# A change to a kernel

A Trainium2 kernel in raw Bass. Each change is traced through the code before it is run; then its result is given, and at the end why.

## The inputs

From the reference program:

~~~python
kernel_name = 'mk_xattn_ffn_d4_seqx_r8_7ae67a'
~~~

The reference program's inputs, by name, type and shape:

~~~text
x: float32 [8, 256, 128]
ctx_1024: float32 [8, 256, 128]
fside_BxSxS2_0: float32 [8, 256, 256]
mask_BxSxS2_bk0: bool [8, 256, 256]
mask_Bx1xSxS2_ik1: int32 [8, 1, 256, 256]
mask_Bx1xSxS2_if1: int32 [8, 1, 256, 256]
L0_xattn_position_bias: float32 [16, 256, 256]
L0_xattn_Wq: float32 [1024, 128]
L0_xattn_Wk: float32 [1024, 128]
L0_xattn_Wv: float32 [1024, 128]
L0_xattn_Wo: float32 [128, 1024]
L0_ffn_keys: float32 [16, 128]
L0_ffn_w1: float32 [16, 512, 128]
L0_ffn_b1: float32 [16, 512]
L0_ffn_w2: float32 [16, 128, 512]
L0_ffn_b2: float32 [16, 128]
L0_ffn_rw: float32 [16, 128]
L0_ffn_rb: float32 [16]
L1_xattn_Wq: float32 [128, 128]
L1_xattn_bq: float32 [128]
L1_xattn_Wk: float32 [128, 128]
L1_xattn_bk: float32 [128]
L1_xattn_Wv: float32 [128, 128]
L1_xattn_bv: float32 [128]
L1_xattn_Wo: float32 [128, 128]
L1_xattn_bo: float32 [128]
L1_ffn_gate_w: float32 [8, 128]
L1_ffn_lb_bias: float32 [8]
L1_ffn_expert_gate_w: float32 [8, 64, 128]
L1_ffn_expert_up_w: float32 [8, 64, 128]
L1_ffn_expert_down_w: float32 [8, 128, 64]
L1_ffn_shared_gate_w: float32 [128, 128]
L1_ffn_shared_up_w: float32 [128, 128]
L1_ffn_shared_down_w: float32 [128, 128]
L2_ffn_gate_w: float32 [16, 128]
L2_ffn_w1: float32 [16, 64, 128]
L2_ffn_w2: float32 [16, 128, 64]
L2_ffn_sfc1: float32 [256, 128]
L2_ffn_sfc2: float32 [256, 128]
L2_ffn_sfc3: float32 [128, 256]
L3_xattn_Wq: float32 [128, 128]
L3_xattn_bq: float32 [128]
L3_xattn_Wk: float32 [128, 128]
L3_xattn_bk: float32 [128]
L3_xattn_Wv: float32 [128, 128]
L3_xattn_bv: float32 [128]
L3_xattn_Wo: float32 [128, 128]
L3_xattn_bo: float32 [128]
L3_ffn_fast_b: float32 [16, 16]
L3_ffn_w_fc: float32 [512, 128]
L3_ffn_w_proj: float32 [128, 512]
L3_ffn_u: float32 [512, 16]
L3_ffn_v: float32 [16, 128]
L3_ffn_gate: float32 []
~~~

## The kernel

This version passes the check below. Parts that the changes do not touch are left out, as marked.

~~~python
from contextlib import ExitStack
from itertools import product
import numpy as np
import concourse.bass as bass
from concourse import mybir
F32 = mybir.dt.float32
F16 = mybir.dt.float16
BF16 = mybir.dt.bfloat16
I32 = mybir.dt.int32
U32 = mybir.dt.uint32
U8 = mybir.dt.uint8
ALU = mybir.AluOpType
ACT = mybir.ActivationFunctionType
AX = mybir.AxisListType
P = 128
B = 8
S = 256
SB = S // P
D = 128
TILES = B * SB
CHUNK = 512
CT = CHUNK // P
CHUNKS = B * S // CHUNK
H = 16
HG = 4
GROUPS = H // HG
DH0 = 64
DH = D // H
PAIRS = H // 2
# ... lines 30 to 34 left out
BIG = 1e30
# ... lines 36 to 39 left out
def shape_constants():
# ... lines 41 to 56 left out
    row = p % 32
    split = np.stack([-(row // 8 >= 2).astype(float), -(row // 8 % 2 == 1).astype(float)], 1)
    causal = (np.arange(P // 2)[None, :] >= p[:, None] % (P // 2)).astype(float)
    own = (p[:, None] // DH % HG == np.arange(HG)[None, :]).astype(float)
    block = (p[:, None] // DH == p[None, :] // DH).astype(float)
    expert = (np.arange(EMAX)[:, None, None] == 2 * np.arange(EMAX // 2)[None, :, None] + p[None, None, :] // 64)
    rows_of = np.stack([64 * (np.arange(HG) % 2) + 32 * (np.arange(HG) // 2), 32 * np.arange(HG)])
    drop = -((p[None, :, None] >= rows_of[:, None, :]) & (p[None, :, None] < rows_of[:, None, :] + 3)).astype(float)
    drop = np.broadcast_to(drop.transpose(1, 0, 2)[:, :, :, None], (P, 2, HG, P)).reshape(P, 2 * HG, P)
# ... lines 66 to 98 left out
def build(nc, io, out, upto=99):
    ctx = ExitStack()
    with ctx:
        def sem(name):
            return ctx.enter_context(nc.semaphore(name))
        psum = ctx.enter_context(nc.psum_tensor("bank", [P, 8 * 512], F32))
        bank = [psum[:, k * 512:(k + 1) * 512] for k in range(8)]
        width = 53100
        sbuf = ctx.enter_context(nc.sbuf_tensor("sbuf", [P, width], F32))
        top = [0]
        def take(shape, dt=F32):
            n = int(np.prod(shape))
            words = -(-n * mybir.dt.size(dt) // 32) * 8
            assert top[0] + words <= width, (top[0], words)
            flat = sbuf[:, top[0]:top[0] + words]
            top[0] += words
            flat = (flat if dt == F32 else flat.bitcast(dt))[:, 0:n]
            if len(shape) == 2:
                flat = flat.rearrange("p (a b) -> p a b", b=shape[1])
            if len(shape) == 3:
                flat = flat.rearrange("p (a b c) -> p a b c", b=shape[1], c=shape[2])
            return flat
# ... lines 121 to 123 left out
        eye16 = take([P], BF16)
        ones = take([P])
        drop = take([2 * HG, P], BF16)
# ... lines 127 to 129 left out
        drop32 = take([2 * HG, P])
        top[0] = 36800
        far = {}
        for name, shape in (
            ("keys_t", [EMAX]), ("rw_t", [EMAX]), ("rb", [EMAX]), ("b2", [D]), ("at", [EMAX]),
            ("wq1", [HG, P]), ("wk1", [HG, P]), ("wv1", [D]), ("wo1", [D]), ("bq1", [HG]), ("bk1", [HG]),
# ... lines 136 to 138 left out
            ("wq3", [HG, P]), ("wk3", [HG, P]), ("wv3", [D]), ("wo3", [D]), ("bq3", [HG]), ("bk3", [HG]),
            ("bv3", [D]), ("bo3", [D]),
            ("w_fc", [4, D]), ("w_proj", [F0]), ("u_t", [F0]), ("v", [D]), ("fast_b", [16]), ("gate", [1]),
            ("causal", [P // 2]), ("own", [HG]), ("block", [P]), ("turn", [4 * SB * D]),
# ... lines 143 to 169 left out
        def start_vector(v):
# ... lines 171 to 174 left out
            v.tensor_copy(eye16, eye).then_inc(eyes_ready, 1)
# ... lines 176 to 273 left out
        def gate(layer):
# ... lines 275 to 290 left out
            def vector(v):
# ... lines 292 to 328 left out
                else:
# ... lines 330 to 332 left out
                    c.step(v.tensor_reduce(wsum, w, AX.X, ALU.add)).settle()
# ... lines 334 to 348 left out
                if layer == 1:
                    v.tensor_reduce(sums[:, 0:E], G.rearrange("p t e -> p e t"), AX.X, ALU.add)
                    v.tensor_reduce(sums[:, E:2 * E], C.rearrange("p t e -> p e t"), AX.X, ALU.add).then_inc(g_ready, 2)
# ... lines 352 to 411 left out
        NP = H // 2
# ... lines 413 to 417 left out
        def plan(first, last, jobs):
            project_at, out_at = PROJECT_AT[jobs], OUT_AT[jobs]
            for n in range(NP):
                ahead = divmod(n + SCORES_AHEAD, NP)
# ... lines 422 to 428 left out
                if n >= 1 or not first:
                    yield "high", *((0, n - 1) if n else (-1, NP - 1))
                if n >= MIX_BEHIND:
                    yield "mix", 0, n - MIX_BEHIND
                elif not first:
                    yield "mix", -1, NP + n - MIX_BEHIND
# ... lines 435 to 459 left out
        def close(jobs):
            yield "high", 0, NP - 1
            for n in range(NP - MIX_BEHIND, NP):
# ... lines 463 to 483 left out
        def attention(layer, need_t):
# ... lines 485 to 487 left out
            s = {k: sem(L + k) for k in (
# ... lines 489 to 492 left out
                "maxed",
# ... lines 494 to 518 left out
            HW = 2 * S
# ... lines 520 to 524 left out
            row_max = take([2, SB, HG])
            parts = take([SB, P], BF16)
            part_of = parts.rearrange("p m (j r) -> p m j r", r=P // HG)
            shift = take([2, S], BF16)
            if wide:
                wq, wk0, wv, wo = take([1024]), take([1024]), take([1024]), take([PAIRS, D])
                bias_t = take([H, 2 * S])
                bias_q = take([H, 2 * S], BF16)
# ... lines 533 to 537 left out
                add_q = [take([2 * S], BF16) for _ in range(2)]
            else:
# ... lines 540 to 547 left out
                bqs = take([HG])
                if layer == 1:
# ... lines 550 to 553 left out
                    add_q = [take([2 * S], BF16) for _ in range(2)]
# ... lines 555 to 560 left out
            S_BANK, W_BANK, O_BANK, PR, TR = (0, 1), (2, 3), (4, 5), 6, 7
            s_pair = psum[:, 512 * S_BANK[0]:512 * S_BANK[0] + 2 * HW]
            w_pair = psum[:, 512 * W_BANK[0]:512 * W_BANK[0] + 2 * HW]
            JOBS = 12 if wide else 5
            QK_JOBS = 8 if wide else 4
            AHEAD = 0 if wide else 1
            def pair_no(q, n):
                return q.b * NP + n
            def heads_of(n):
                if wide:
                    return [(2 * n + c, slice(64 * c, 64 * c + 64), 2 * (n % 2) + c) for c in range(2)]
                return [(2 * n + c, slice(32 * j, 32 * j + 32), HG + j) for c, j in enumerate((2 * (n % 2), 2 * (n % 2) + 1))]
# ... lines 573 to 612 left out
            def sync(sp):
# ... lines 614 to 639 left out
                if wide:
                    for g in range(GROUPS):
                        sp.dma_start(bias_t[:, HG * g:HG * g + HG, :], io["bias0_t"][:, HG * g:HG * g + HG, :])\
# ... lines 643 to 651 left out
            def pool(g):
                if wide:
                    for k in range(GROUPS):
                        g.dma_start(bias_q[:, HG * k:HG * k + HG, :], io["bias0_q"][:, HG * k:HG * k + HG, :])\
# ... lines 656 to 668 left out
                def low(g_, q, n):
                    g_.wait_ge(s["highs"], pair_no(q, n) + 1)
                    for c in range(2):
                        cols = slice(c * HW, (c + 1) * HW)
                        g_.tensor_tensor(p_low[:, n % PROBS, cols], exps[:, n % EXPS, cols], p_high[:, n % PROBS, cols],
# ... lines 674 to 678 left out
            def tensor(pe):
# ... lines 680 to 710 left out
                def scores(pe, q, n):
                    wait(pe, s["maxed"], pair_no(q, n))
# ... lines 713 to 716 left out
                    for m in range(SB):
                        for c, (h, rows, _) in enumerate(heads_of(n)):
                            o = bank[S_BANK[c]][:, m * S:(m + 1) * S]
# ... lines 720 to 723 left out
                            last = pe.matmul(o, lhs, rhs, start=m == 0, stop=m == 1 and not masked, skip_group_check=True)
                    if masked:
# ... lines 726 to 729 left out
                        for c, (h, _, _) in enumerate(heads_of(n)):
                            sc = bank[S_BANK[c]]
                            if wide:
                                pe.matmul(sc[:, :], eye16, bias_q[:, h, :], start=False, stop=False, skip_group_check=True)
                            last = pe.matmul(sc[:, :], eye16, add_q[q.p], start=False, stop=True, skip_group_check=True)
                    last.then_inc(s["scored"], 1)
                def maxima(pe, q, g):
# ... lines 737 to 740 left out
                    for m in range(SB):
                        last = pe.transpose(to[:, m * P:(m + 1) * P], parts[:, m, :], eye16)
                    last.then_inc(s["turned"], 1)
                def weigh(pe, q, n):
# ... lines 745 to 747 left out
                    if wide:
                        for c in range(2):
                            pe.matmul(bank[W_BANK[c]][:, :], eye16, add_t[q.p], start=True, stop=False, skip_group_check=True)
                    if n % 2 == 0:
                        pe.wait_ge(s["shifts"], group(q, n // 2) + 1)
                    for c, (_, rows, at) in enumerate(heads_of(n)):
                        sh = shift[rows, (n // 2) % 2, :].unsqueeze(1).to_broadcast([rows.stop - rows.start, SB, S])
                        pe.matmul(bank[W_BANK[c]][:, :], drop[rows, at, :], sh, start=not wide, stop=False, skip_group_check=True)
                    if wide and n % 2 == 0:
                        pe.wait_ge(s["halved"], q.b * JOBS + n + 2)
                    for m in range(SB):
                        for k, (a, b_) in enumerate(((kh, qh), (kl, qh), (kh, ql)) if wide else ((ks, qs),)):
                            for c, (_, rows, _) in enumerate(heads_of(n)):
                                t = n if wide else n // 2
                                last = pe.matmul(bank[W_BANK[c]][:, m * S:(m + 1) * S], a[q.p][rows, t, m * P:(m + 1) * P],
                                                 b_[q.p][rows, t, :], start=False, stop=m == 1 and k == (2 if wide else 0),
                                                 skip_group_check=True)
                    last.then_inc(s["weighed"], 1)
                def mix(pe, q, n):
# ... lines 767 to 773 left out
                    for c, (h, _, _) in enumerate(heads_of(n)):
# ... lines 775 to 777 left out
                        for m in range(SB):
                            at = (c * SB + m) * VS if wide else (m * H + h) * VS
                            for t in range(SB):
                                keys = slice(c * HW + t * S + m * P, c * HW + t * S + (m + 1) * P)
                                for k, (a, b_) in enumerate(((p_high, vh), (p_high, vl), (p_low, vh))):
                                    last = pe.matmul(o[:, at:at + VS], a[:, n % PROBS, keys], b_[:, t, :],
                                                     start=first and m == 0 and t == 0 and k == 0, stop=t == 1 and k == 2,
                                                     skip_group_check=True)
# ... lines 786 to 811 left out
            def scalar(act):
# ... lines 813 to 815 left out
                def project(act, q, k):
# ... lines 817 to 820 left out
                    if wide or k >= QK_JOBS:
                        if k == 0:
                            wait(act, s["weighed"], q.b * NP - NP)
                        if k == QK_JOBS:
                            act.wait_ge(s["vready"], 4)
                            wait(act, s["mixed"], q.b * NP - NP)
# ... lines 827 to 872 left out
            def vector(v):
# ... lines 874 to 884 left out
                def masks(v, q, k):
                    if not masked:
                        return
                    to = (add_q, add_t)[k][q.p]
                    if wide:
                        v.wait_ge(mask_in[q.p], q.i * 32 + 32)
                        if k == 1:
                            wait(v, s["weighed"], q.b * NP - NP)
                        last = v.tensor_scalar(to, raw[q.p][:, 1 - k, :], 0.0, -BIG, ALU.is_equal, ALU.mult)
                    else:
                        v.wait_ge(mask_in[q.p], q.i * 64 + 64)
                        wait(v, s["masks"], q.b * 2 + k)
                        if k == 0:
                            wait(v, s["scored"], q.b * NP - NP)
                        c.step(v.tensor_scalar(low, raw_m[:, 1 - k, :], 0.0, -BIG, ALU.is_equal, ALU.mult)).settle()
                        last = v.tensor_tensor(to, low, raw_b[:, 1 - k, :], ALU.add)
                    last.then_inc(s["masks"], 1)
                def split_(v, q, k):
# ... lines 903 to 910 left out
                    if k == 0:
                        wait(v, s["weighed"], q.b * NP - NP)
# ... lines 913 to 916 left out
                def scores(v, q, n):
                    v.wait_ge(s["scored"], pair_no(q, n) + 1)
                    at = slice(n % 2, HG, 2) if wide else slice(2 * (n % 2), 2 * (n % 2) + 2)
                    v.tensor_reduce(row_max[:, (n // 2) % 2, :, at].rearrange("p m j -> p j m"),
                                    s_pair.rearrange("p (j m c) -> p j m c", j=2, c=S), AX.X, ALU.max).then_inc(s["maxed"], 1)
                def cut(v, q, g):
                    v.wait_ge(s["maxed"], group(q, g) * 2 + 2)
                    if not (isinstance(q.b, int) and q.b == g == 0):
                        v.wait_ge(s["turned"], 1 + (tr_job("maxima", q, g - 1) if g else tr_job("maxima", q.move(-1), GROUPS - 1)))
                    rm = row_max[:, g % 2, :, :]
# ... lines 927 to 946 left out
                def mix(v, q, n):
# ... lines 948 to 954 left out
                    c.step(v.tensor_scalar(rd, o[:, :, :, hd], 1 / BIG, None, ALU.max)).settle()
# ... lines 956 to 959 left out
                def gather(v, q, _):
                    if wide:
                        return
                    v.wait_ge(s["mixed"], q.b * NP + NP)
# ... lines 964 to 985 left out
        def narrow_attention(layer, normed):
            masked = layer == 1
            L = f"n{layer}_"
            s = {k: sem(L + k) for k in (
# ... lines 990 to 994 left out
                "maxed",
# ... lines 996 to 1012 left out
            HW = 2 * S
            JOBS, QK = 5, 4
            PER_BATCH, AHEAD = PAIRS, 3
            EXPS = 4
            S_BANK, W_BANK, O_BANK, PR, TR = (0, 1), (2, 3), (4, 5), 6, 7
            s_pair, w_pair = psum[:, 0:2 * HW], psum[:, 2 * HW:4 * HW]
# ... lines 1019 to 1024 left out
            VW = GROUPS * (HG * 32 + DH)
# ... lines 1026 to 1029 left out
            row_max = take([2, SB, HG])
# ... lines 1031 to 1035 left out
            bqs = take([HG])
            if masked:
# ... lines 1038 to 1041 left out
                add_q = [take([HW], BF16) for _ in range(2)]
# ... lines 1043 to 1047 left out
            def rows_of(n):
                return [slice(32 * j, 32 * j + 32) for j in (2 * (n % 2), 2 * (n % 2) + 1)]
# ... lines 1050 to 1083 left out
            def tensor(pe):
# ... lines 1085 to 1109 left out
                def scores(u):
                    b, n = divmod(u, PER_BATCH)
                    wait(pe, s["maxed"], u)
                    if n % 4 == 0:
                        pe.wait_ge(s["halved"], b * QK + n // 2 + 2)
                    for m in range(SB):
                        for c, rows in enumerate(rows_of(n)):
                            last = pe.matmul(bank[S_BANK[c]][:, m * S:(m + 1) * S], qs[b % 2][rows, n // 2, m * P:(m + 1) * P],
                                             ks[b % 2][rows, n // 2, :], start=m == 0, stop=m == 1 and not masked,
                                             skip_group_check=True)
                    if masked:
                        if n == 0:
                            pe.wait_ge(s["masks"], 2 * b + 1)
                        for c in range(2):
                            last = pe.matmul(bank[S_BANK[c]][:, :], eye16, add_q[b % 2], start=False, stop=True,
                                             skip_group_check=True)
                    last.then_inc(s["scored"], 1)
                def maxima(Q):
# ... lines 1128 to 1130 left out
                    for m in range(SB):
                        last = pe.transpose(to[:, m * P:(m + 1) * P], parts[:, m, :], eye16)
                    last.then_inc(s["turned"], 1)
                def weigh(u):
# ... lines 1135 to 1138 left out
                    for c, rows in enumerate(rows_of(n)):
                        sh = shift[rows, (u // 2) % 2, :].unsqueeze(1).to_broadcast([32, SB, S])
                        pe.matmul(bank[W_BANK[c]][:, :], drop[rows, HG + rows.start // 32, :], sh, start=True, stop=False,
                                  skip_group_check=True)
                    for m in range(SB):
                        for c, rows in enumerate(rows_of(n)):
                            last = pe.matmul(bank[W_BANK[c]][:, m * S:(m + 1) * S], ks[b % 2][rows, n // 2, m * P:(m + 1) * P],
                                             qs[b % 2][rows, n // 2, :], start=False, stop=m == 1, skip_group_check=True)
                    last.then_inc(s["weighed"], 1)
                def mix(Q, part):
# ... lines 1149 to 1154 left out
                    for m in range(SB):
                        for j in range(HG):
                            at = g * HG * 32 + 32 * j
                            lhs = tens[:, g, :] if part else val[b % 2][:, m, at:at + 32]
                            at = (j % 2) * HW + m * S
                            last = pe.matmul(bank[O_BANK[b % 2]][32 * j:32 * j + 32, part * S:part * S + S], lhs,
                                             exps[:, (2 * Q + j // 2) % EXPS, at:at + S], start=g == part == m == 0,
                                             stop=g == GROUPS - 1 and m == SB - 1, skip_group_check=True)
# ... lines 1163 to 1196 left out
            def scalar(act):
                act.wait_ge(far_in, 16 * FAR_LOADS)
                act.wait_ge(s["ready"], 4)
                def project(b, k):
# ... lines 1201 to 1209 left out
                    else:
                        wait(act, s["mixed"], 2 * GROUPS * (b - 1))
                        for t in range(SB):
                            last = act.activation(
                                val[b % 2][:, t, :].rearrange("p (g c) -> p g c", g=GROUPS)[:, :, 0:HG * 32]
                                .rearrange("p g (j c) -> p g j c", c=32)[:, :, :, 0:DH],
                                src[:, t * D:(t + 1) * D].rearrange("p (g j d) -> p g j d", j=HG, d=DH), ACT.Copy)
# ... lines 1217 to 1239 left out
            def vector(v):
# ... lines 1241 to 1249 left out
                def masks(b, k):
# ... lines 1251 to 1253 left out
                    to = (add_q, add_t)[k][b % 2]
                    c.step(v.tensor_scalar(low, raw_m[:, 1 - k, :], 0.0, -BIG, ALU.is_equal, ALU.mult)).settle()
                    v.tensor_tensor(to, low, raw_b[:, 1 - k, :], ALU.add).then_inc(s["masks"], 1)
                def scores(u):
                    v.wait_ge(s["scored"], u + 1)
                    at = slice(2 * (u % 2), 2 * (u % 2) + 2)
                    v.tensor_reduce(row_max[:, (u // 2) % 2, :, at].rearrange("p m j -> p j m"),
                                    s_pair.rearrange("p (j m c) -> p j m c", j=2, c=S), AX.X, ALU.max).then_inc(s["maxed"], 1)
                def cut(Q):
                    v.wait_ge(s["maxed"], 2 * Q + 2)
                    wait(v, s["turned"], Q)
                    rm = row_max[:, Q % 2, :, :]
# ... lines 1266 to 1303 left out
                        if (u + AHEAD) % 2:
                            cut((u + AHEAD) // 2)
                    if masked and b + 1 < B and n in (4, 6):
                        masks(b + 1, n // 2 - 2)
                    if b and n == 2:
                        norm_out(b - 1)
                    if b and n == 6:
                        out(b - 1)
                norm_out(B - 1)
                out(B - 1)
            programs["sync"].append(sync)
            programs["gpsimd"].append(pool)
            programs["tensor"].append(tensor)
            programs["scalar"].append(scalar)
            programs["vector"].append(vector)
        def wide_attention(normed):
            s = {k: sem("w0_" + k) for k in (
                "projected",
                "evacuated",
                "halved",
                "scored",
                "maxed",
                "cut",
                "turned",
                "shifts",
                "weighed",
                "biased",
                "exps",
                "probs",
                "mixed",
                "rden",
                "gathered",
                "turned_out",
                "att_t",
                "outed",
                "masks",
                "vready",
            )}
            ctx_in = [sem(f"w0_ctx_in{p}") for p in range(2)]
            mask_in = [sem(f"w0_mask_in{p}") for p in range(2)]
            x0 = x_steps[0]
            x_steps[0] += SB * B
            HW = 2 * S
            VS = DH0 + 2
            JOBS, QK, NP, AHEAD, BEHIND = 12, 8, PAIRS, 3, 2
            UNITS, QUADS = B * PAIRS, B * GROUPS
            JOBS_AT = ((0, 1), (2, 3), (4, 5), (), (), (6, 7), (8, 9), (10, 11))
            OUT_AT = (3, 4)
            PROBS = 4
            S_BANK, W_BANK, O_BANK, PR_BANK, TR = (0, 1), (2, 3), 4, (5, 6), 7
            s_pair, w_pair = psum[:, 0:2 * HW], psum[:, 2 * HW:4 * HW]
            top[0] = phases
            qh, ql, kh, kl = ([take([PAIRS, S], F16) for _ in range(2)] for _ in range(4))
            ctx_t = [take([S]) for _ in range(2)]
            x32 = take([2, HW])
            exps = take([2, 2 * HW])
            p_high = take([PROBS, 2 * HW], F16)
            p_low = take([PROBS, 2 * HW], F16)
            biased = take([2, 2 * HW])
            row_max = take([2, SB, HG])
            parts = take([SB, P], BF16)
            part_of = parts.rearrange("p m (j r) -> p m j r", r=32)
            shift = take([2, S], BF16)
            wq, wk0, wv, wo = take([1024]), take([1024]), take([1024]), take([PAIRS, D])
            bias_t = take([H, HW])
            bias_q = take([H, HW], BF16)
            rden = take([2, SB])
            att = [take([SB, H * DH0]) for _ in range(2)]
            att_t = take([PAIRS, S])
            raw = [take([2, HW], U8) for _ in range(2)]
            add_t = [take([HW], BF16) for _ in range(2)]
            add_q = [take([HW], BF16) for _ in range(2)]
            val = [take([SB, 2, H * VS], F16) for _ in range(2)]
            slots = [("job", 0, k) for k in range(JOBS)]
            for b, n in product(range(B + 1), range(NP)):
                if b < B:
                    slots += [("job", b + 1, k) for k in JOBS_AT[n] if b + 1 < B]
                if b and n in OUT_AT:
                    slots.append(("out", b - 1, OUT_AT.index(n)))
            slot_of = {name: k for k, name in enumerate(slots)}
            def pr_bank(*name):
                return bank[PR_BANK[slot_of[name] % 2]]
            def wait_pr_free(pe, *name):
                at = slot_of[name] - 2
                if at >= 0:
                    kind, b, k = slots[at]
                    if kind == "job":
                        pe.wait_ge(s["evacuated"], b * JOBS + k + 1)
                    else:
                        pe.wait_ge(x_done, x0 + SB * b + k + 1)
            def heads_of(n):
                return [(2 * n + c, slice(64 * c, 64 * c + 64), 2 * (n % 2) + c) for c in range(2)]
            def part_tiles(b, k):
                src = pr_bank("job", b, k)
                if k < QK:
                    pair, kind = divmod(k, 2)
                    return ([w[b % 2][:, 2 * pair:2 * pair + 2, :] for w in ((qh, ql), (kh, kl))[kind]],
                            src[:, :].rearrange("p (c s) -> p c s", s=S))
                t, hf = divmod(k - QK, 2)
                n = H // 2
                return ([val[b % 2][:, t, c, hf * n * VS:(hf + 1) * n * VS].rearrange("p (h c) -> p h c", c=VS)[:, :, 0:DH0]
                         for c in range(2)], src[:, :].rearrange("p (h d) -> p h d", d=DH0))
            def like(flat, tile):
                return flat.rearrange("p (a b) -> p a b", b=tile.shape[2])
            def sync(sp):
                def contexts(b):
                    if b >= 2:
                        sp.wait_ge(s["projected"], (b - 2) * JOBS + JOBS)
                    sp.dma_start(ctx_t[b % 2], io["ctx_t"][:, b * S:b * S + S]).then_inc(ctx_in[b % 2], 16)
                def masks(b):
                    if b >= 2:
                        sp.wait_ge(s["masks"], 2 * (b - 1))
                    for k, name in enumerate(("mask0_t", "mask0_q")):
                        sp.dma_start(raw[b % 2][:, k, :], io[name][b:b + 1].rearrange("b p c -> p (b c)"))\
                          .then_inc(mask_in[b % 2], 16)
                contexts(0)
                for tile, name in ((wq, "wq0"), (wk0, "wk0"), (wv, "wv0"), (wo, "wo0")):
                    sp.dma_start(tile, io[name]).then_inc(w0_in, 16)
                masks(0)
                contexts(1)
                for g in range(GROUPS):
                    sp.dma_start(bias_t[:, HG * g:HG * g + HG, :], io["bias0_t"][:, HG * g:HG * g + HG, :])\
                      .then_inc(biast_in[g], 16)
                masks(1)
                for b in range(2, B):
                    contexts(b)
                    masks(b)
            def pool(g):
                for k in range(GROUPS):
                    g.dma_start(bias_q[:, HG * k:HG * k + HG, :], io["bias0_q"][:, HG * k:HG * k + HG, :])\
                     .then_inc(biasq_in[k], 16)
                for p in range(2):
                    g.memset(val[p], 0.0).then_inc(s["vready"], 1)
                g.wait_ge(s["vready"], 2)
                for p in range(2):
                    g.memset(val[p][:, :, 0, :].rearrange("p t (h c) -> p t h c", c=VS)[:, :, :, DH0:DH0 + 1], 1.0)\
                     .then_inc(s["vready"], 1)
                def split_(b, k):
                    g.wait_ge(s["evacuated"], b * JOBS + k + 1)
                    to, _ = part_tiles(b, k)
                    g.tensor_tensor(to[1], like(x32[:, k % 2, :], to[1]), to[0], ALU.subtract).then_inc(s["halved"], 1)
                def low(u):
                    g.wait_ge(s["exps"], u + 1)
                    for c in range(2):
                        cols = slice(c * HW, (c + 1) * HW)
                        g.tensor_tensor(p_low[:, u % PROBS, cols], exps[:, u % 2, cols], p_high[:, u % PROBS, cols],
                                        ALU.subtract).then_inc(s["probs"], 1)
                for k in range(JOBS):
                    split_(0, k)
                for u in range(UNITS):
                    b, n = divmod(u, NP)
                    jobs = JOBS_AT[n] if b + 1 < B else ()
                    for k in jobs[:1]:
                        split_(b + 1, k)
                    low(u)
                    for k in jobs[1:]:
                        split_(b + 1, k)
            def tensor(pe):
                pe.wait_ge(eyes_ready, 3)
                pe.wait_ge(w0_in, 64)
                pe.wait_ge(nrm_xt, normed)
                def project(b, k):
                    wait_pr_free(pe, "job", b, k)
                    if k == 0:
                        pe.wait_ge(ctx_in[b % 2], b // 2 * 16 + 16)
                    to = pr_bank("job", b, k)
                    xt = xn_t[:, b * S:b * S + S]
                    ct = ctx_t[b % 2]
                    if k < QK:
                        pair, kind = divmod(k, 2)
                        for c in range(2):
                            m = 2 * pair + c
                            last = pe.matmul(to[:, c * S:(c + 1) * S], (wq, wk0)[kind][:, m * P:(m + 1) * P],
                                             ct if kind else xt, start=True, stop=True)
                    else:
                        t, hf = divmod(k - QK, 2)
                        last = pe.matmul(to[:, :], ct[:, t * P:(t + 1) * P], wv[:, hf * 512:(hf + 1) * 512],
                                         start=True, stop=True)
                    last.then_inc(s["projected"], 1)
                def scores(u):
                    b, n = divmod(u, NP)
                    wait(pe, s["maxed"], u)
                    if n % 2 == 0:
                        pe.wait_ge(s["evacuated"], b * JOBS + n + 2)
                    for m in range(SB):
# ... lines 1489 to 1501 stand in the diff
                    pe.wait_ge(s["cut"], 2 * Q + 2)
                    wait(pe, s["shifts"], Q)
                    wait(pe, s["att_t"], Q - 2)
                    to = bank[TR][:, 0:S // 2].bitcast(BF16)
                    for m in range(SB):
                        last = pe.transpose(to[:, m * P:(m + 1) * P], parts[:, m, :], eye16)
                    last.then_inc(s["turned"], 1)
                def weigh(u):
                    b, n = divmod(u, NP)
                    wait(pe, s["biased"], u)
                    if n == 0:
                        pe.wait_ge(s["masks"], b * 2 + 2)
                    for c in range(2):
                        pe.matmul(bank[W_BANK[c]][:, :], eye16, add_t[b % 2], start=True, stop=False, skip_group_check=True)
                    if n % 2 == 0:
                        pe.wait_ge(s["shifts"], u // 2 + 1)
                    for c, (_, rows, at) in enumerate(heads_of(n)):
                        sh = shift[rows, (u // 2) % 2, :].unsqueeze(1).to_broadcast([64, SB, S])
                        pe.matmul(bank[W_BANK[c]][:, :], drop[rows, at, :], sh, start=False, stop=False, skip_group_check=True)
                    if n % 2 == 0:
                        pe.wait_ge(s["halved"], b * JOBS + n + 2)
                    for m in range(SB):
                        for k, (a, b_) in enumerate(((kh, qh), (kl, qh), (kh, ql))):
                            for c, (_, rows, _) in enumerate(heads_of(n)):
                                last = pe.matmul(bank[W_BANK[c]][:, m * S:(m + 1) * S], a[b % 2][rows, n, m * P:(m + 1) * P],
                                                 b_[b % 2][rows, n, :], start=False, stop=m == 1 and k == 2,
                                                 skip_group_check=True)
                    last.then_inc(s["weighed"], 1)
                def mix(u):
                    b, n = divmod(u, NP)
                    if n == 0:
                        pe.wait_ge(s["halved"], b * JOBS + JOBS)
                    wait(pe, s["gathered"], u)
                    o = bank[O_BANK]
                    for c, (h, _, _) in enumerate(heads_of(n)):
                        pe.wait_ge(s["probs"], 2 * u + c + 1)
                        vh, vl = (val[b % 2][:, :, k, h * VS:(h + 1) * VS] for k in range(2))
                        for m in range(SB):
                            at = (c * SB + m) * VS
                            for t in range(SB):
                                keys = slice(c * HW + t * S + m * P, c * HW + t * S + (m + 1) * P)
                                for k, (a, b_) in enumerate(((p_high, vh), (p_high, vl), (p_low, vh))):
                                    last = pe.matmul(o[:, at:at + VS], a[:, u % PROBS, keys], b_[:, t, :],
                                                     start=c == m == t == k == 0, stop=t == 1 and k == 2,
                                                     skip_group_check=True)
                    last.then_inc(s["mixed"], 1)
                def turn_out(T):
                    b, k = divmod(T, GROUPS)
                    pe.wait_ge(s["gathered"], b * NP + 2 * k + 2)
                    pe.wait_ge(s["shifts"], min(T + 3, QUADS))
                    wait(pe, s["att_t"], T)
                    for c in range(2):
                        n = 2 * k + c
                        for m in range(SB):
                            last = pe.transpose(bank[TR][:, (c * SB + m) * P:(c * SB + m + 1) * P],
                                                att[b % 2][:, m, n * P:(n + 1) * P], eye)
                    last.then_inc(s["turned_out"], 1)
                def out(b, m):
                    pe.wait_ge(s["att_t"], b * GROUPS + GROUPS)
                    wait_pr_free(pe, "out", b, m)
                    for t in range(PAIRS):
                        last = pe.matmul(pr_bank("out", b, m)[:, 0:P], att_t[:, t, m * P:(m + 1) * P], wo[:, t, :],
                                         start=t == 0, stop=t == PAIRS - 1)
                    last.then_inc(s["outed"], 1)
                for k in range(JOBS):
                    project(0, k)
                for u in range(AHEAD):
                    scores(u)
                    if u == 1:
                        maxima(0)
                for u in range(UNITS):
                    b, n = divmod(u, NP)
# ... lines 1574 to 1581 left out
                    if u >= BEHIND:
                        mix(u - BEHIND)
                    for k in jobs[1:]:
                        project(b + 1, k)
                    if b and n in OUT_AT:
                        out(b - 1, OUT_AT.index(n))
                    if n % 2 == 0 and u // 2 >= 2:
                        turn_out(u // 2 - 2)
                for u in range(UNITS, UNITS + BEHIND):
                    mix(u - BEHIND)
                for T in range(QUADS - 2, QUADS):
                    turn_out(T)
                for m in range(SB):
                    out(B - 1, m)
            def scalar(act):
                def project(b, k):
                    act.wait_ge(s["projected"], b * JOBS + k + 1)
                    wait(act, s["halved"], b * JOBS + k - 1)
                    if k == 0:
                        wait(act, s["weighed"], (b - 1) * NP)
                    if k == QK:
                        act.wait_ge(s["vready"], 4)
                        wait(act, s["mixed"], (b - 1) * NP)
                    scale = DH0 ** -0.5 if k < QK and k % 2 == 0 else 1.0
                    to, src = part_tiles(b, k)
                    act.activation(like(x32[:, k % 2, :], to[0]), src, ACT.Copy, scale=scale)
                    act.activation(to[0], src, ACT.Copy, scale=scale).then_inc(s["evacuated"], 1)
                def maxima(Q):
                    act.wait_ge(s["turned"], Q + 1)
                    wait(act, s["weighed"], 2 * (Q - 1))
                    act.activation(shift[:, Q % 2, :], bank[TR][:, 0:S // 2].bitcast(BF16), ACT.Copy).then_inc(s["shifts"], 1)
                def expo(u):
                    wait(act, s["probs"], 2 * (u - 1))
                    act.wait_ge(s["biased"], u + 1)
                    act.activation(exps[:, u % 2, :], biased[:, u % 2, :], ACT.Exp)
                    wait(act, s["mixed"], u - PROBS + 1)
                    act.activation(p_high[:, u % PROBS, :], biased[:, u % 2, :], ACT.Exp).then_inc(s["exps"], 1)
                def turn_out(T):
                    b, k = divmod(T, GROUPS)
                    act.wait_ge(s["turned_out"], T + 1)
                    wait(act, s["outed"], SB * b)
                    act.activation(att_t[:, 2 * k:2 * k + 2, :], bank[TR][:, :].rearrange("p (n c) -> p n c", c=S),
                                   ACT.Copy).then_inc(s["att_t"], 1)
                for k in range(JOBS):
                    project(0, k)
                maxima(0)
                for u in range(UNITS):
                    b, n = divmod(u, NP)
                    jobs = JOBS_AT[n] if b + 1 < B else ()
                    for k in jobs[:1]:
                        project(b + 1, k)
                    if n % 2 and u // 2 + 1 < QUADS:
                        maxima(u // 2 + 1)
                    expo(u)
                    for k in jobs[1:]:
                        project(b + 1, k)
                    if n % 2 == 0 and u // 2 >= 2:
                        turn_out(u // 2 - 2)
                for T in range(QUADS - 2, QUADS):
                    turn_out(T)
            def vector(v):
                c = dve(v)
                v.wait_ge(w0_in, 64)
                c.step(v.memset(parts, 0.0)).settle()
                c.step(v.memset(part_of[:, :, :, 2], -LIFT)).settle()
                def masks(b, k):
                    v.wait_ge(mask_in[b % 2], b // 2 * 32 + 32)
                    if k == 1:
                        wait(v, s["weighed"], (b - 1) * NP)
                    v.tensor_scalar((add_q, add_t)[k][b % 2], raw[b % 2][:, 1 - k, :], 0.0, -BIG, ALU.is_equal, ALU.mult)\
# ... lines 1652 to 1659 stand in the diff
                    rm = row_max[:, Q % 2, :, :]
                    v.tensor_scalar(part_of[:, :, :, 0], rm, FLOOR, None, ALU.max).then_inc(s["cut"], 1)
                    v.wait_ge(s["cut"], 2 * Q + 1)
                    v.scalar_tensor_tensor(part_of[:, :, :, 1], rm, FLOOR, part_of[:, :, :, 0], ALU.max, ALU.subtract)\
                     .then_inc(s["cut"], 1)
                def weigh(u):
                    n = u % NP
                    v.wait_ge(s["weighed"], u + 1)
                    wait(v, s["exps"], u - 1)
                    if u < NP and n % 2 == 0:
                        v.wait_ge(biast_in[n // 2], 16)
                    v.tensor_tensor(biased[:, u % 2, :].rearrange("p (j c) -> p j c", c=HW),
                                    w_pair.rearrange("p (j c) -> p j c", c=HW), bias_t[:, 2 * n:2 * n + 2, :], ALU.add)\
                     .then_inc(s["biased"], 1)
                def gather(u):
                    b, n = divmod(u, NP)
                    v.wait_ge(s["mixed"], u + 1)
                    o = bank[O_BANK][:, 0:2 * SB * VS].rearrange("p (j m c) -> p j m c", j=2, c=VS)
                    wait(v, s["gathered"], u)
                    v.tensor_scalar(rden, o[:, :, :, DH0].rearrange("p j m -> p j m"), 1 / BIG, None, ALU.max)\
                     .then_inc(s["rden"], 1)
                    v.wait_ge(s["rden"], 2 * u + 1)
                    v.reciprocal(rden, rden).then_inc(s["rden"], 1)
                    v.wait_ge(s["rden"], 2 * u + 2)
                    to = att[b % 2].rearrange("p m (h d) -> p h m d", d=DH0)[:, 2 * n:2 * n + 2]
                    v.tensor_tensor(to, o[:, :, :, 0:DH0], rden.unsqueeze(3).to_broadcast([P, 2, SB, DH0]), ALU.mult)\
                     .then_inc(s["gathered"], 1)
                def out(b, m):
                    v.wait_ge(s["outed"], SB * b + m + 1)
                    xs = x[:, SB * b + m, :]
                    v.tensor_tensor(xs, pr_bank("out", b, m)[:, 0:P], xs, ALU.add).then_inc(x_done, 1)
                for k in range(2):
                    masks(0, k)
                for u in range(AHEAD):
                    scores(u)
                    if u == 1:
                        cut(0)
                for u in range(UNITS):
                    b, n = divmod(u, NP)
                    weigh(u)
                    if u + AHEAD < UNITS:
                        scores(u + AHEAD)
                        if (u + AHEAD) % 2:
                            cut((u + AHEAD) // 2)
                    if u >= BEHIND:
                        gather(u - BEHIND)
                    if b and n in OUT_AT:
                        out(b - 1, OUT_AT.index(n))
                    if b + 1 < B and n in (1, 5):
                        masks(b + 1, n // 4)
                for u in range(UNITS, UNITS + BEHIND):
                    gather(u - BEHIND)
                for m in range(SB):
                    out(B - 1, m)
            programs["sync"].append(sync)
            programs["gpsimd"].append(pool)
            programs["tensor"].append(tensor)
            programs["scalar"].append(scalar)
            programs["vector"].append(vector)
        def experts0(gated):
            s = {k: sem("e0_" + k) for k in (
                "x16",
                "w16",
                "up",
                "hidden",
                "low",
                "down",
                "added",
            )}
            w_in = [sem(f"e0_w_in{p}") for p in range(2)]
# ... lines 1730 to 1763 left out
            def pool(g):
                g.sem_inc(s["low"], LOW_AHEAD)
                g.wait_ge(nrm_xt, normed)
                for k in range(CHUNKS):
                    c = slice(k * CHUNK, (k + 1) * CHUNK)
# ... lines 1769 to 1776 left out
            def tensor(pe):
# ... lines 1778 to 1792 left out
                def down(i, u):
# ... lines 1794 to 1798 left out
                    for j in range(CT):
                        for k, (h, w) in enumerate(PASSES):
                            last = pe.matmul(bank[4 + out_no % 2][:, j * P:(j + 1) * P],
# ... lines 1802 to 1804 left out
                                             skip_group_check=True)
# ... lines 1806 to 1865 left out
        def feed_forward(layer, waits):
# ... lines 1867 to 1906 left out
            def pool(g):
                g.wait_ge(nrm_xt, normed)
                for k in range(CHUNKS):
                    c = slice(k * CHUNK, (k + 1) * CHUNK)
# ... lines 1911 to 1932 left out
            def tensor(pe):
# ... lines 1934 to 1951 left out
                with pe.Fori(0, CHUNKS // 2) as i:
                    def inner(u):
# ... lines 1954 to 1956 left out
                        cols = bass.ds((i * 2 + p) * CHUNK, CHUNK)
                        if layer == 3:
                            last = pe.matmul(bank[u % 2][:, :], wg[:, t * P:(t + 1) * P], xn_t[:, cols], start=True, stop=True)
                        else:
                            tu = t - (routed if layer == 2 else 0)
                            for b0, w16, at in ((0, wg16, t), (2, wu16, tu)):
                                if b0 and not up_of(t):
                                    continue
                                for k, (w, xk) in enumerate(((0, 0), (0, 1), (1, 0))):
                                    last = pe.matmul(bank[b0 + u % 2][:, :], w16[:, w, at * P:(at + 1) * P],
                                                     x16[:, xk, cols], start=k == 0, stop=k == 2)
                        if gated(t):
                            for k, (w, gk) in enumerate(SPREAD_PASSES):
                                last = pe.matmul(bank[4 + u % 2][:, :], spread16[0:E, w, t * P:(t + 1) * P],
                                                 gates16[0:E, gk, cols], start=k == 0, stop=k == 1)
                        last.then_inc(s["inner"], 1)
                    def down(u):
# ... lines 1974 to 1977 left out
                        for j in range(CT):
                            last = pe.matmul(bank[6 + p][:, j * P:(j + 1) * P], hid[:, u % K, j * P:(j + 1) * P],
                                             wd[:, t, :], start=t == 0 and j == 0, stop=t == NT - 1,
                                             skip_group_check=True)
# ... lines 1982 to 1995 left out
            def vector(v):
                c = dve(v)
                v.sem_inc(s["hidden"], K)
                if layer == 3:
                    v.wait_ge(made_pe, 1)
                    v.tensor_copy(low[0:16, :], bank[0][0:16, :]).then_inc(made, 1)
                    for n, (w, to, shape) in enumerate(((far["w_fc"], fc_e, 4), (far["w_proj"], proj_e, 1))):
# ... lines 2003 to 2009 left out
                        c.step(v.tensor_reduce(sc, t3, AX.X, ALU.add)).settle()
# ... lines 2011 to 2064 left out
        def retention():
# ... lines 2066 to 2093 left out
            VW = HG * (GROUPS * 32 + DH)
# ... lines 2095 to 2098 left out
            q_own = [take([HG, S]) for _ in range(2)]
            prob = [take([H // 2, SB, C]) for _ in range(4)]
            scored = psum[:, 0:GROUPS * 512].rearrange("p (g j t c) -> p g j t c", j=HG, t=SB, c=C)
# ... lines 2102 to 2119 left out
            def pool(g):
# ... lines 2121 to 2124 left out
                for b in range(B):
                    at = slice(b * SB, (b + 1) * SB)
# ... lines 2127 to 2131 left out
            def tensor(pe):
# ... lines 2133 to 2141 left out
                def scores(b, k):
                    pe.wait_ge(s["spread"], b + 1)
                    wait(pe, s["masked"], 2 * (b - 1) + k + 1)
                    for t, half in product(range(SB), range(2)):
# ... lines 2146 to 2151 left out
                def state(b):
                    wait(pe, s["kept"], b)
                    k0, k1, v0, v1 = key[:, SB * b, :], key[:, SB * b + 1, :], tok[:, SB * b, :], tok[:, SB * b + 1, :]
                    pe.matmul(bank[5][:, 0:P], k0[0:C], v0[0:C], start=True, stop=True, skip_group_check=True)
                    pe.matmul(bank[5][:, P:2 * P], k0, v0, start=False, stop=True, skip_group_check=True)
                    pe.matmul(bank[5][:, 2 * P:3 * P], k0, v0, start=False, stop=False, skip_group_check=True)
                    pe.matmul(bank[5][:, 2 * P:3 * P], k1[0:C], v1[0:C], start=False, stop=True, skip_group_check=True)                      .then_inc(s["state"], 1)
                def mix(b, k):
# ... lines 2160 to 2164 left out
                    for t, j in product(range(SB), range(HG)):
                        for half, g in product(range(2), range(2 * k, 2 * k + 2)):
                            rows = slice(C * half, C * half + C)
                            at = j * GROUPS * 32 + 32 * g
                            last = pe.matmul(out_at(half)[32 * g:32 * g + 32, t * C:(t + 1) * C],
                                             val[b % 2][rows, t, at:at + 32], p[rows, HG * (g % 2) + j, t, :],
                                             start=t == j == 0, stop=j == HG - 1 and t == half == 0,
                                             skip_group_check=True)
                    last.then_inc(s["mixed"], 1)
                def inter(b):
                    pe.wait_ge(s["kept"], b + 1)
                    for k in range(3):
                        t, half = divmod(k + 1, 2)
                        last = pe.matmul(out_at(half)[:, t * C:(t + 1) * C], kept[b % 2][:, k, :],
                                         q_t[b % 2][:, (k + 1) * C:(k + 2) * C], start=False, stop=True,
                                         skip_group_check=True)
# ... lines 2181 to 2200 left out
            def scalar(act):
# ... lines 2202 to 2209 left out
                for b in range(B):
# ... lines 2211 to 2215 left out
                    for j in range(HG):
                        act.activation(q_own[b % 2][:, j, :], bank[4][:, 0:S], ACT.Copy, scale=far["own"][:, j:j + 1])
                    act.activation(q_t[b % 2], bank[4][:, 0:S], ACT.Copy).then_inc(s["spread"], 1)
                    for t in range(SB):
                        last = act.activation(
                            val[b % 2][:, t, :].rearrange("p (j c) -> p j c", j=HG)[:, :, 0:GROUPS * 32]
                            .rearrange("p j (g c) -> p j g c", c=32)[:, :, :, 0:DH],
                            tok[:, SB * b + t, :].rearrange("p (g j d) -> p j g d", j=HG, d=DH), ACT.Copy)
# ... lines 2224 to 2319 left out
def laid_out(a):
# ... lines 2321 to 2345 left out
    rows = (HG * np.arange(GROUPS)[:, None, None] + np.arange(HG)[None, :, None]) * DH + np.arange(32)[None, None] % DH
    rows = rows.reshape(GROUPS, P)
    for n in (1, 3):
# ... lines 2349 to 2352 left out
        r[f"wo{n}"] = f[f"L{n}_xattn_Wo"].T.reshape(GROUPS, HG, DH, D).transpose(1, 0, 2, 3).reshape(D, D)
# ... lines 2354 to 2389 left out
~~~

## The check

Each version is built for the chip and then run in the instruction-level simulator with its race detector on. The run must end, and the outputs must be finite and agree with the reference within bounds. A version can fail by a data race, a semaphore race, a deadlock, NaN or inf, wrong values, a read of memory that it has not written, or a refusal by the build. The simulator fills memory that was never written with NaN and refuses most reads of bytes that still belong to an earlier tile.

## Change 1, to the kernel above

~~~diff
--- before.py
+++ after.py
@@ -1489,13 +1489,10 @@
                         for c, (h, rows, _) in enumerate(heads_of(n)):
                             pe.matmul(bank[S_BANK[c]][:, m * S:(m + 1) * S], qh[b % 2][rows, n, m * P:(m + 1) * P],
                                       kh[b % 2][rows, n, :], start=m == 0, stop=False, skip_group_check=True)
-                    if n == 0:
-                        pe.wait_ge(s["masks"], b * 2 + 1)
                     if b == 0 and n % 2 == 0:
                         pe.wait_ge(biasq_in[n // 2], 16)
                     for c, (h, _, _) in enumerate(heads_of(n)):
-                        pe.matmul(bank[S_BANK[c]][:, :], eye16, bias_q[:, h, :], start=False, stop=False, skip_group_check=True)
-                        last = pe.matmul(bank[S_BANK[c]][:, :], eye16, add_q[b % 2], start=False, stop=True,
+                        last = pe.matmul(bank[S_BANK[c]][:, :], eye16, bias_q[:, h, :], start=False, stop=True,
                                          skip_group_check=True)
                     last.then_inc(s["scored"], 1)
                 def maxima(Q):
@@ -1652,8 +1649,14 @@
                      .then_inc(s["masks"], 1)
                 def scores(u):
                     v.wait_ge(s["scored"], u + 1)
-                    v.tensor_reduce(row_max[:, (u // 2) % 2, :, slice(u % 2, HG, 2)].rearrange("p m j -> p j m"),
-                                    s_pair.rearrange("p (j m c) -> p j m c", j=2, c=S), AX.X, ALU.max).then_inc(s["maxed"], 1)
+                    if u % NP == 0:
+                        v.wait_ge(s["masks"], u // NP * 2 + 1)
+                    for j, m in product(range(2), range(SB)):
+                        cols = slice(m * S, (m + 1) * S)
+                        h = u % 2 + 2 * j
+                        last = v.tensor_tensor_reduce(bank[S_BANK[j]][:, cols], bank[S_BANK[j]][:, cols], add_q[u // NP % 2][:, cols], 1.0, -BIG,
+                                                      ALU.add, ALU.max, row_max[:, (u // 2) % 2, m, h:h + 1])
+                    last.then_inc(s["maxed"], 1)
                 def cut(Q):
                     v.wait_ge(s["maxed"], 2 * Q + 2)
                     wait(v, s["turned"], Q)
~~~

### Trace

1. The diff, hunk by hunk.
 - PE `scores(u)` in `wide_attention`: the wait on `masks` at `b * 2 + 1` goes. The matmul that adds `add_q[b % 2]` to banks 0 and 1 goes. The `bias_q` matmul becomes `last`, with `stop=True`, and carries the `scored` increment.
 - DVE `scores(u)`: one `tensor_reduce` over `s_pair` becomes four `tensor_tensor_reduce` calls. Each takes a 256-column half of bank 0 or 1 plus a half of `add_q[u // NP % 2]`, writes the sum back in place, and puts a maximum in one column of `row_max`. A wait on `masks` is added at `u % NP == 0`. `maxed` is incremented once, on the last call.

2. Indices. The old output was `row_max[:, (u // 2) % 2, :, slice(u % 2, HG, 2)]` with j outer: for u=0 columns 0 and 2, for u=1 columns 1 and 3. The new `h = u % 2 + 2 * j` gives 0, 2 for u=0 and 1, 3 for u=1. Bank j of `S_BANK = (0, 1)` starts at word 512j of `psum`, and `s_pair` split as (j m c) puts (j, m) at 512j + 256m, which is `bank[j][:, m*256:(m+1)*256]`. At u=63: pair slot 1, columns 1 and 3, mask buffer 63//8%2 = 1. These match the old placement.

3. Does the mask slice line up? `add_q` is `take([HW], BF16)`, 512 wide. The removed matmul added all 512 columns through `eye16` to the whole bank, so column m*256+c met score column m*256+c. The new `cols` is used on both operands. All three tensor shapes are [128, 256] and the accumulator output is [128, 1]. They agree.

4. Who writes `add_q` before the read? DVE `masks(b, 0)` writes `(add_q, add_t)[0][b % 2]` and increments `masks`. For b=0 both mask calls precede `scores(0)`, which waits for `masks` >= 1; the first increment is that of `masks(0, 0)`. For batch 1, `scores(8)` runs in iteration u=5, and `masks(1, 0)` ran at n=1 of batch 0, bringing the count to 3. The wait is 8//8*2+1 = 3. For batch 7, `scores(56)` runs at u=53 and waits for 15; `masks(7, 0)` ran at u=49 and gave 15. The increment is earlier on the same queue, so there is no cycle. The Trainium skill's VectorE page warns that DRAIN does not make a same-engine read after a write safe; this wait on the producer's increment is what covers it. Later units of the batch follow behind that wait.

5. Can `add_q` be overwritten while in use? `masks(b+1, 0)` at n=1 writes parity (b+1)%2, last read by the calls of batch b-1. Those ended with `scores(8b-1)`, issued at iteration 8b-4. Writer and reader are now both DVE instructions. Between them, `cut` waits for `maxed` >= 2Q+2, met by the last read's own increment: Q = 4b-1 gives 8b. The reads are complete before the write.

6. Does another engine rely on the removed PE wait? PE `weigh` still has its own `pe.wait_ge(s["masks"], b * 2 + 2)` before `add_t`. Sync waits for `masks` >= 2*(b-1) before reloading `raw`, and only `masks` reads `raw`. PE no longer touches `add_q`. Nothing else depended on it.

7. PE side of banks 0 and 1. The qh/kh matmuls write m=0 with `start=True` and m=1 with `start=False`, then `bias_q` accumulates over 512 columns. The `biasq_in` wait stands before `bias_q`. Increment on the last matmul: the TensorE page of the Trainium skill states that matmuls complete in program order, so `scored` covers both banks. Dropping the fifth addend leaves group structure intact, and the last matmul in each bank has `stop=True`.

8. DVE now writes PSUM. Could PE's next `scores` collide with it? PE `scores(u+1)` starts with `wait(pe, s["maxed"], u + 1)`. The increment of unit u sits on the fourth call (j=1, m=1). Earlier calls (0,0), (0,1), (1,0) carry none; the skill says the VectorE queue is strict FIFO and that the next op does not start until the pipe empties. The kernel's ScalarE `expo` is shaped likewise, with `exps` written by an uncounted activation whose data `low` reads after the next one's increment. At u=0, the count is 1 after all four, and PE's unit 1 waits for 1. At u=62, 63 is needed and reached. No other engine uses banks 0 and 1 here; W uses 2 and 3, O 4, PR 5 and 6, TR 7.

9. Do the DVE writes disturb the accumulation of the next unit? By the PSUM page of the Trainium skill, VectorE writes neither set nor clear the written bits. The next m=0 matmul with `start=True` clears the bits of the whole bank on the quadrants it writes, all four here, so m=1 with `start=False` overwrites the masked leftovers instead of adding. For c=0 and c=1 the banks differ, so neither clear harms the other. Stale -1e30 values do not leak.

10. Operands. Inputs: one PSUM fp32 tensor and one SBUF bf16 tensor, within the one-PSUM-input rule. The output is fp32 in PSUM, legal as a 4-byte write. Mixed fp32 and bf16 inputs occur already in `scalar_tensor_tensor(part_of..., rm, FLOOR, part_of...)`. The accumulator target is fp32 SBUF, so no low-precision accumulation. Input and output patterns are identical, and a PSUM operand excludes the 2-port modes whose split disturbs partial overlaps. The Trainium skill does not give this method's argument order; read as out, in0, in1, scale, initial value, op0, op1, accumulator, every argument fits.

11. Value. With scale 1.0 the element is score + bias + mask, where mask is 0 or about -1e30. The initial -1e30 in a maximum changes nothing of consequence: `cut` then clamps with `FLOOR`, whose definition is left out. A fully masked row gave about -1e30 before too. The addition moves from PSUM to fp32 DVE arithmetic, adding 0 exactly where unmasked. Everything stays finite.

12. `row_max` reuse and reads. The four calls write different words. `cut(Q)` waits for `maxed` >= 2Q+2, that is, for both units' last calls, before reading. Unit 2Q+4 rewrites the slot read by `cut(Q)`; in between, `cut` itself waited for `cut` >= 2Q+1, which covers the first op's read, and `cut(Q+1)` waited for `turned` >= Q+1, which PE `maxima(Q)` raises after its wait for `cut` >= 2Q+2, the second op's own increment, as before. `maxed` still rises by one per unit, 64 in total.

13. Weighing. The riskiest new access is the in-place DVE write to banks 0 and 1, closed by PE's `wait(pe, s["maxed"], u)` and by `start=m == 0`. The moved mask read is closed by the `masks` wait. What remains is the builder's treatment of the new instruction with a PSUM output and an accumulator, on which no printed line speaks against. The forecast is that the version passes.

Verdict before the run: it passes the check (chance of passing: 77 in 100).

### Result

The version passed the check. It also gave the right result on a Trainium2 chip.

## Why change 1 passed

A near version failed with a data race:

~~~text
RaceCondition: Single-core race (core 0)
WRITE(sbuf) without proper synchronization with prior op WRITE(sbuf) which is DVE instruction #58, but this WRITE is only synchronized with DVE instructions through #56.
Prior Instruction I-3687 : DVE TENSOR_TENSOR_REDUCE_ADD_MAX wait:S[w0_masks]>=1 out=[dt.bfloat16@sbuf_set+103136:[[106200, 128], [1, 256]], dt.float32@sbuf_set+22872:[[53100, 128], [1, 1]]] in=[dt.float32@bank_set:[[4096, 128], [1, 256]], dt.bfloat16@sbuf_set+93664:[[106200, 128], [1, 256]], -1000000000000000000000000000000, 1] isa_opcode=174 verify=True op_name=TENSOR_TENSOR_REDUCE_ADD_MAX rd1_en=True subdim=0 shape=CustomDveShape.TTSS imm2=0.0 row=1 perf_max=0 stateful=False 
[cut]
~~~

From that version to this one:

~~~diff
--- before.py
+++ after.py
@@ -1375,5 +1375,4 @@
             add_q = [take([HW], BF16) for _ in range(2)]
             val = [take([SB, 2, H * VS], F16) for _ in range(2)]
-            summed = take([S], BF16)
             slots = [("job", 0, k) for k in range(JOBS)]
             for b, n in product(range(B + 1), range(NP)):
@@ -1655,6 +1654,6 @@
                     for j, m in product(range(2), range(SB)):
                         cols = slice(m * S, (m + 1) * S)
-                        h = 2 * (u % 2) + j
-                        last = v.tensor_tensor_reduce(summed, bank[S_BANK[j]][:, cols], add_q[u // NP % 2][:, cols], 1.0, -BIG,
+                        h = u % 2 + 2 * j
+                        last = v.tensor_tensor_reduce(bank[S_BANK[j]][:, cols], bank[S_BANK[j]][:, cols], add_q[u // NP % 2][:, cols], 1.0, -BIG,
                                                       ALU.add, ALU.max, row_max[:, (u // 2) % 2, m, h:h + 1])
                     last.then_inc(s["maxed"], 1)
~~~

The easiest place to break is the elementwise output that each `tensor_tensor_reduce` must write, although only its maximum is used. The near version sent all four outputs to one `summed`, with no wait between the calls. Its message names two DVE writes to SBUF. The prior one, #58, carries `wait:S[w0_masks]>=1`, a bf16 output of 256 columns and a one-word fp32 output, so it is the first call of unit 0. The later write, likely the next call, was synchronized only through #56.

Here the output is `bank[S_BANK[j]][:, cols]`. The four (j, m) pairs give four disjoint 256-column halves, and `row_max[..., m, h:h + 1]` gives four different words. Each call's output lies exactly over its own input. The next unit reaches the same banks through `maxed`, then PE's `wait(pe, s["maxed"], u)`, then `scored`.

The rule, from the message, is that two DVE writes to the same bytes need synchronization; queue order is not accepted.

The near version's `h = 2 * (u % 2) + j` also differs from the columns the old `slice(u % 2, HG, 2)` filled. Its run stopped at the race, so the effect of that is not run. The mask moved from the PE to the DVE stays ordered by the added `masks` wait.

The trace in hindsight. The forecast was right. Steps 2 and 8 hold the deciding facts: disjoint halves per call and the `maxed` wait; no step asks whether the four elementwise outputs collide with each other; step 12 asks it only of the words in `row_max`. Step 7 is false in "the fifth addend": per bank the mask was the fourth matmul, and the third addend of an element. Step 8 is false in "the next op does not start until the pipe empties" for these calls: the VectorE page adds that an op that is not held starts earlier, and calls 2 to 4 start in the same quadrant as the call before. The result settles step 13's doubt about the builder and step 10's argument order, which was a guess. Step 11 left `FLOOR` to a left-out line.

To carry over. When one DVE reduction is split into several calls that also write a full elementwise output, check that those outputs are disjoint or separated by a wait, even if nobody reads them, and that each maximum keeps its old column.
